# A change to a kernel

A Trainium2 kernel in raw Bass. Each change is traced through the code before it is run; then its result is given, and at the end why.

## The inputs

From the reference program:

~~~python
kernel_name = 'mk_conv_seq_d1_conv_nchw512_e7a863'
_drawn_inputs = setup_inputs
def setup_inputs(seed: int = 0):
    np.random.seed(seed)
    _w = jnp.asarray
    def _rec_inputs():
        import jax
        import jax.numpy as jnp
        _gk = jax.random.key(seed)
        x = -0.0001732 + 1 * jax.random.normal(jax.random.fold_in(_gk, 1), (4, 512, 48, 48), jnp.float32)
        return x
    x = _rec_inputs()
    def _L0_conv_setup():
        import jax, jax.numpy as jnp
        import numpy as np
        import math
        C = 512
        N_HEADS = 8
        N_GROUPS = 32
        EPS = 1e-05
        key = jax.random.key(seed)
        k1, k2, k3 = jax.random.split(key, 3)
        B, H, W = (4, 48, 48)
        x = jax.random.normal(k1, (B, C, H, W), dtype=jnp.float32)
        gn_w = jnp.ones((C,), jnp.float32)
        gn_b = jnp.zeros((C,), jnp.float32)
        qkv_w = jax.random.normal(k2, (3 * C, C), jnp.float32) * (1.0 / math.sqrt(C))
        qkv_b = jnp.zeros((3 * C,), jnp.float32)
        proj_w = jax.random.normal(k3, (C, C), jnp.float32) * (1.0 / math.sqrt(C))
        proj_b = jnp.zeros((C,), jnp.float32)
        return {'x': x, 'gn_w': gn_w, 'gn_b': gn_b, 'qkv_w': qkv_w, 'qkv_b': qkv_b, 'proj_w': proj_w, 'proj_b': proj_b}
    _L0_conv_all = _L0_conv_setup()
    _L0_conv_in = {k: v for k, v in _L0_conv_all.items() if k in ('gn_w', 'gn_b', 'qkv_w', 'qkv_b', 'proj_w', 'proj_b', )}
    del _L0_conv_all
    return {
        "x": x,
        "L0_conv_gn_w": _L0_conv_in["gn_w"],
        "L0_conv_gn_b": _L0_conv_in["gn_b"],
        "L0_conv_qkv_w": _L0_conv_in["qkv_w"],
        "L0_conv_qkv_b": _L0_conv_in["qkv_b"],
        "L0_conv_proj_w": _L0_conv_in["proj_w"],
        "L0_conv_proj_b": _L0_conv_in["proj_b"],
    }
def setup_inputs(seed=0):
    import zlib
    import numpy as np
    out = dict(_drawn_inputs(seed))
    spreads = {'L0_conv_gn_w': (1.0, 0.2),
     'L0_conv_gn_b': (0.0, 0.1),
     'L0_conv_qkv_b': (0.0, 0.1),
     'L0_conv_proj_b': (0.0, 0.1)}
    factors = {}
    for name, (base, spread) in spreads.items():
        noise = np.random.default_rng([zlib.crc32(name.encode()), seed]).standard_normal(out[name].shape)
        drawn = base * np.exp(spread * noise) if base else spread * noise
        out[name] = jnp.asarray(drawn.astype(out[name].dtype))
    for name, factor in factors.items():
        out[name] = (out[name] * factor).astype(out[name].dtype)
    return out
~~~

## The kernel

This version passes the check below. Parts that the changes do not touch are left out, as marked.

~~~python
import concourse.bass as bass
from concourse import mybir
from contextlib import ExitStack
def attention_block_program(nc, x, gn_w, gn_b, wqkv_t, bqk, bv, wproj_t, bproj, att, out):
    fp32 = mybir.dt.float32
    fp32r = mybir.dt.float32r
    ALU = mybir.AluOpType
    ACT = mybir.ActivationFunctionType
    AX = mybir.AxisListType
    B, C, T = x.shape
    H = 8
    D = C // H
    CT = C // 128
# ... lines 14 to 16 left out
    PAIRS = H // 2
    N = 384
    CH = T // N
    QT = N // 128
    KT = T // 128
# ... lines 22 to 28 left out
    VG = KT // 3
# ... lines 30 to 32 left out
    XPARTS = 3
    XW = T // XPARTS
    XITEMS = CT * XPARTS
    PIECES = 4
    FIN_AFTER = 2
    AHEAD = KT + 6
    UNIT_KEYS = (256, 512)
    EARLY_Q = 2
    PROBS_PRIMED = AHEAD + 1
    INNER, LAST = range(2)
    PARTS = 4
    SPREAD = (((0, 0, 2), (1, 2, 4)), ((3, 0, 1), (4, 1, 2), (5, 2, 4)), ((6, 0, 1), (7, 1, 2), (8, 2, 4)))
    LAST_OWN_Q = (((0, 0, 2), (1, 2, 4)), ((3, 0, 2), (4, 2, 4)), ((5, 0, 2), (6, 2, 4)), ((7, 0, 2), (8, 2, 4)))
    FINAL_OWN_Q = (((0, 0, 2), (1, 2, 4)), ((4, 0, 1), (6, 1, 2), (8, 2, 3), (10, 3, 4)),
                   ((12, 0, 1), (14, 1, 2), (16, 2, 3), (18, 3, 4)), ((21, 0, 1), (23, 1, 2), (25, 2, 3), (27, 3, 4)))
    LAST_RUNS = ((13, (1, 1, 2)), (16, (1, 1, 1, 1)),
                 *((r + d, n) for r in (21, 30, 39) for d, n in ((0, (1, 1, 2)), (3, (1, 1, 2)), (6, (2, 2)))),
                 *((r, (2, 2)) for r in (48, 50, 52)))
# ... lines 51 to 56 stand in the diff
    def kind_of(p):
        return LAST if p == PAIRS - 1 else INNER
    def batch_plan(more_batches):
        before, after = ([[] for _ in range(PAIRS * SLOTS)] for _ in range(2))
        def whole(at, s, key):
            at[s].append((key, 0, PARTS))
        for p in range(PAIRS):
            s0, kind = p * SLOTS, kind_of(p)
            own_q = [("q", p, c) for c in range(EARLY_Q, CH)]
            next_k = [("k", p + 1, c) for c in range(CH)]
            next_q = [("q", p + 1, c) for c in range(EARLY_Q)]
            next_v = [("v", p + 1, g) for g in range(VG)]
            if kind == INNER:
                for n, key in enumerate(own_q + next_k + next_q + next_v):
                    for s, a, b in SPREAD[n % 3]:
                        before[s0 + n // 3 * BLOCK_SLOTS + s].append((key, a, b))
            else:
                for key, parts in zip(own_q, LAST_OWN_Q if more_batches else FINAL_OWN_Q):
                    for s, a, b in parts:
                        before[s0 + s].append((key, a, b))
                if more_batches:
                    for key, (s, parts) in zip(next_k + next_q + next_v, LAST_RUNS):
                        done = 0
                        for n in parts:
                            before[s0 + s].append((key, done, done + n))
                            s, done = s + 1, done + n
            if p == PAIRS - 2 and more_batches:
                whole(before, s0 + MEAN_SLOT, ("groupmean", PAIRS, 0))
                whole(before, s0 + VAR_SLOT, ("groupvar", PAIRS, 0))
# ... lines 86 to 89 left out
    def completed(items):
        return [key for key, _, b in items if b == PARTS]
    PLANS = [batch_plan(True), batch_plan(False)]
    TAIL = ("finish", PAIRS - 1, CH - 1)
    def stream_uses(plan):
        before, after = plan
        keys = [k for i in range(PAIRS * SLOTS) for k in completed(before[i] + after[i])] + [TAIL]
        return {k: n for n, k in enumerate(keys)}
    USES = [stream_uses(plan) for plan in PLANS]
    def prep_numbers(keys):
        return {k: n for n, k in enumerate(k for k in keys if k[0] in "qk")}
# ... lines 101 to 117 stand in the diff
    FIRST_UNITS = [k for k in FIRST if k[0] == "aux"]
    def first_count(bank):
        return sum(1 for k, _ in FIRST_USES.values() if k == bank)
    def use(b, last, key):
        return 0, first_count(0) + len(USES[0]) * b + USES[last][key]
    def prep_number(b, last, key):
        return len(FIRST_PREPS) + len(PREPS[0]) * b + PREPS[last][key]
    def unit_at(s, last):
        u = s + AHEAD
# ... lines 127 to 129 left out
    neg_rows = nc.dram_tensor("neg_rows", (2 * QT, 128), fp32, kind="Internal").ap()
    def ends_block(unit):
        _, qt, kc = unit
        return kc == CH - 1 and qt % QT == QT - 1
    def block_of(unit):
        p, qt, _ = unit
        return p * CH + qt // QT
    with ExitStack() as ctx:
        def sb(name, shape, dt=fp32):
            return ctx.enter_context(nc.sbuf_tensor(name, shape, dt))
        def sem(name):
            return ctx.enter_context(nc.semaphore(name))
        q_hi = sb("q_hi", [128, T], fp32r)
        q_lo = sb("q_lo", [128, T], fp32r)
        k_hi = [sb(f"k_hi{i}", [128, T], fp32r) for i in range(2)]
        k_lo = [sb(f"k_lo{i}", [128, T], fp32r) for i in range(2)]
        seeds = [sb(f"seeds{i}", [128, 2 * N]) for i in range(2)]
        xn = sb("xn", [128, CT, T])
        xtile = sb("xtile", [128, XPARTS, XW])
# ... lines 149 to 156 left out
        wq = sb("wq", [128, CT, 128])
        wk = sb("wk", [128, CT, 128])
        wv = sb("wv", [128, CT, 128])
        wproj_hi = sb("wproj_hi", [128, CT, C], fp32r)
        wproj_lo = sb("wproj_lo", [128, CT, C], fp32r)
# ... lines 162 to 164 left out
        groups = sb("groups", [128, 128])
        ones = sb("ones", [128, D])
# ... lines 167 to 169 left out
        bias_q = sb("bias_q", [128, H])
        bias_k = sb("bias_k", [128, H])
        spare = sb("spare", [128, 1])
        warm = sb("warm", [128, 1])
# ... lines 174 to 178 left out
        gw, gb, pb, bvs = cols(0), cols(1), cols(2), cols(3)
        next_a, next_b, res_a, res_b = cols(4), cols(5), cols(6), cols(7)
# ... lines 181 to 183 left out
        def unit_keys(kc):
            start = kc // 2 * sum(UNIT_KEYS) + kc % 2 * UNIT_KEYS[0]
            return slice(start, start + UNIT_KEYS[kc % 2])
        def head(e):
            return slice(e * D, (e + 1) * D)
        def pair_bias(bias, p):
            return bias[:, p % PAIRS * 2:p % PAIRS * 2 + 1]
# ... lines 191 to 198 left out
        att_raw = [four(xtile[:, :, :].rearrange("p a b -> p (a b)")), att_raw1[:, :, :]]
        att_hi = [att_hi0[:, :, :], four(k_hi[last_keys])]
        att_lo = [att_lo0[:, :, :], four(k_lo[last_keys])]
        wproj_full = xtile[:, :, :].rearrange("p a b -> p (a b)")[:, 0:CT * C].rearrange("p (k n) -> p k n", n=C)
        scores = ctx.enter_context(nc.psum_tensor("scores", [128, 2, 2, 512], fp32))
        oacc = ctx.enter_context(nc.psum_tensor("oacc", [128, 512], fp32))
        aux_banks = ctx.enter_context(nc.psum_tensor("aux_banks", [128, 2, 512], fp32))
        pool_bank = ctx.enter_context(nc.psum_tensor("pool_bank", [128, 512], fp32))
        def bank(u):
            k = u[0]
            return pool_bank[:, :] if k == 0 else scores[:, (k - 1) // 2, (k - 1) % 2, :]
        consts_in = sem("consts_in")
        wproj_in = sem("wproj_in")
        wproj_hi_ready = sem("wproj_hi_ready")
        wproj_lo_ready = sem("wproj_lo_ready")
        wq_in = sem("wq_in")
        wk_in = sem("wk_in")
        wv_in = sem("wv_in")
        x_in = [sem(f"x_in{i}") for i in range(XPARTS)]
        x0_in = [sem(f"x0_in{i}") for i in range(CT)]
        consts_made = sem("consts_made")
        masks_filled = sem("masks_filled")
        stats_taken = sem("stats_taken")
        stats_done = sem("stats_done")
        dev_ready = sem("dev_ready")
        root_ready = sem("root_ready")
        coefs_ready = sem("coefs_ready")
        shift_ready = sem("shift_ready")
# ... lines 227 to 232 stand in the diff
        aux_full = sem("aux_full")
        aux_done = sem("aux_done")
        negated = sem("negated")
        neg_ready = sem("neg_ready")
        neg_out = sem("neg_out")
# ... lines 238 to 250 left out
        att_hi_ready = sem("att_hi_ready")
        att_lo_ready = sem("att_lo_ready")
# ... lines 253 to 256 left out
        stored = [sem(f"stored{i}") for i in range(2)]
        block = ctx.enter_context(nc.Block())
        def first_batch(k):
            return k == 0
        def wait_full(engine, u):
# ... lines 262 to 267 stand in the diff
            t = GS * (BLOCK_SLOTS * (j + 1) + FIN_AFTER) + GS
            return [t, t + 1, t + 2, t + 4]
        def pieces_at():
            at = {}
            for p in range(PAIRS):
                for j in range(CH):
                    if (p, j) != (PAIRS - 1, CH - 1):
                        for i, t in enumerate(fin_steps(j)):
                            at.setdefault(p * STEPS + t, []).append((p * CH + j, i))
# ... lines 277 to 284 left out
        STATS_STEPS = {STATS_S0 + STATS_AT + STATS_EVERY * n: n for n in range(XITEMS)}
        NORM_STEPS = {LAST_S0 + NORM_AT + NORM_EVERY * n: n for n in range(XITEMS)}
        @block.sync
        def _(sp):
# ... lines 289 to 292 left out
            def load_x(b, m):
                if m < XITEMS:
                    i, part = m // XPARTS, m % XPARTS
                else:
                    part, i = (m - XITEMS) // CT, (m - XITEMS) % CT
                buf = m % XPARTS
                sp.dma_start(xtile[:, buf, :], x[bass.ds(b, 1), i * 128:(i + 1) * 128, part * XW:(part + 1) * XW]
                             .rearrange("b c t -> (b c) t")).then_inc(x_in[buf], 16)
            def send_max(n, blk):
                par = blk % 2
                sp.wait_ge(neg_ready, n + 1)
                for i in range(4):
                    sp.dma_start(neg_rows[:, 32 * i:32 * (i + 1)],
                                 neg_cols[32 * i:32 * i + 2 * QT, :]).then_inc(neg_out, 16)
                sp.wait_ge(neg_out, 64 * (n + 1))
                if n >= 2:
                    sp.wait_ge(seeded, PRIMED + KT * (n - 1))
                sp.dma_start(seeds[par][:, :], neg_rows.rearrange("r q -> (r q)").partition_broadcast(128))\
                  .then_inc(seeds_in[par], 16)
# ... lines 312 to 315 left out
            def stream(b, last):
                before, _ = PLANS[last]
                nb = b + 1
                for s in range(BSTEPS):
# ... lines 320 to 326 stand in the diff
                        n = STATS_STEPS[s]
                        sp.wait_ge(stats_taken, XITEMS * (b + 1) + n + 1)
# ... lines 329 to 335 stand in the diff
                        blk = block_of(unit)
                        send_max(BLOCKS * b + blk, blk)
                    if s in PUT_AT:
# ... lines 339 to 345 stand in the diff
                        elif blk == BLOCKS - 2:
                            sp.wait_ge(att_out, PRIMED + 16 * (BLOCKS * b + blk + 1))
                            load_next_att(b, 0)
                    if s % GS < GS - 1:
                        continue
                    for key in completed(before[s // GS]):
                        if key == ("q", p, CH - 1) and not (last and p == PAIRS - 1):
                            wait_full(sp, use(b, last, key))
                            load_weights(wq, (p + 1) % PAIRS, 0, wq_in)
                        elif key == ("k", p + 1, CH - 1) and not (last and p >= PAIRS - 2):
                            wait_full(sp, use(b, last, key))
                            load_weights(wk, (p + 2) % PAIRS, D, wk_in)
                        elif key == ("v", p + 1, VG - 1) and not (last and p >= PAIRS - 2):
                            wait_full(sp, use(b, last, key))
                            load_weights(wv, (p + 2) % PAIRS, 2 * D, wv_in)
            def load_att(b, tc):
                i = tc % 2
                sp.dma_start(att_raw[i], att[:, :, chunk(tc)].rearrange("k c t -> c k t")).then_inc(att_back[i], 16)
            def load_next_att(b, tc):
                sp.wait_ge(att_lo_ready, CT * (CH * b + tc + 1))
# ... lines 366 to 386 left out
            for s in (att_out, stored[0], stored[1]):
                sp.sem_inc(s, PRIMED)
            for i in range(CT):
                sp.dma_start(xn[:, i, :], x[0, i * 128:(i + 1) * 128, :]).then_inc(x0_in[i], 16)
            load_weights(wk, 0, D, wk_in)
            load_weights(wq, 0, 0, wq_in)
            for dst, src in ((gw, gn_w), (gb, gn_b), (pb, bproj), (bvs, bv)):
                sp.dma_start(dst, src).then_inc(consts_in, 16)
            for dst, r in ((bias_q, 0), (bias_k, D)):
                for e in range(2):
                    sp.dma_start(dst[head(e), 0:H - e], bqk[r:r + D, e:H]).then_inc(consts_in, 16)
            load_weights(wv, 0, 2 * D, wv_in)
# ... lines 399 to 407 stand in the diff
                projection(b)
            for b in range(B):
                batch(b, b == B - 1)
            for i in range(2):
# ... lines 412 to 415 left out
            for signal in (wq_in, wk_in, wv_in):
                sp.wait_ge(signal, 32 * PAIRS * B)
        @block.tensor
        def _(pe):
            mm = nc.tensor.matmul
            def bank_for(u):
                if u[1] > 0:
                    pe.wait_ge(bank_free[u[0]], u[1])
                return bank(u)
            def filled(ins, u):
                ins.then_inc(bank_full[u[0]], 1)
            def prep(w, c, u, since=0, until=PARTS):
                to = bank(u) if since else bank_for(u)
                for k in range(CT * since // PARTS, CT * until // PARTS):
                    for e in range(2):
                        last = mm(to[head(e), 0:N], w[:, k, head(e)], xn[:, k, chunk(c)],
                                  start=(k == 0), stop=(k == CT - 1))
                if until == PARTS:
                    filled(last, u)
            def v_group(vg, u, since=0, until=PARTS):
                to = bank(u) if since else bank_for(u)
                for n in range(3 * CT * since // PARTS, 3 * CT * until // PARTS):
                    i, k = n // CT, n % CT
                    for half in range(2):
                        t0 = (3 * vg + i) * 128 + half * D
                        last = mm(to[head(half), i * 128:(i + 1) * 128], xn[:, k, t0:t0 + D],
                                  wv[:, k, :], start=(k == 0), stop=(k == CT - 1))
                if until == PARTS:
                    filled(last, u)
            def max_unit(n, p, qt, kc):
                if n > 0:
                    pe.wait_ge(aux_done, n)
                for e in range(2):
                    last = mm(aux_banks[:, e, 0:UNIT_KEYS[kc % 2]], q_hi[head(e), qt * 128:(qt + 1) * 128],
# ... lines 450 to 457 left out
            def finish(b, blk, u):
                pe.wait_ge(added, PRIMED + ADDS * (BLOCKS * b + blk + 1))
                to = bank_for(u)
# ... lines 461 to 464 left out
            def make_scores(s, b):
# ... lines 466 to 470 left out
                for n, (ks, qs) in enumerate(((k_hi[par], q_hi), (k_lo[par], q_hi), (k_hi[par], q_lo))):
                    for e in range(2):
                        last = mm(slot[:, e, :], ks[head(e), keys], qs[head(e), queries],
                                  start=False, stop=(n == 2), skip_group_check=True)
                last.then_inc(scores_full, 1)
            def open_banks():
                for slot in range(2):
                    for e in range(2):
                        last = mm(scores[:, slot, e, 0:N], k_hi[0][head(e), 0:128], q_hi[head(e), chunk(0)],
                                  start=True, stop=True)
                last.then_inc(banks_opened, 1)
            def make_pv(s, b, last):
                p, t = s // STEPS, s % STEPS
                kt = t % KT
                if t == 0 and p > 0:
                    wait_free(pe, use(b, last, ("v", p, VG - 1)))
# ... lines 487 to 489 left out
                for e in range(2):
                    ins = mm(oacc[head(e), 0:N], vals[p % 2][:, kt, head(e)],
                             prob(s)[:, e * N:(e + 1) * N], start=(kt == 0), stop=(kt == KT - 1))
                ins.then_inc(pv_done, 1)
            def unit_of_step(s, b, last):
# ... lines 495 to 497 left out
                p, qt, kc = unit
                if kc == 0 and qt % QT == 0:
                    if qt == 0:
                        wait_free(pe, use(b, last, ("k", p, CH - 1)))
                    wait_free(pe, use(b, last, ("q", p, qt // QT)))
                max_unit(AHEAD + BSTEPS * b + s, p, qt, kc)
            def behind(key, since, until, b, last):
# ... lines 505 to 507 left out
                if kind == "q":
                    if since == 0:
                        pe.wait_ge(wq_in, 32 * (pairs + 1))
                    prep(wq, i, u, since, until)
                elif kind == "k":
# ... lines 513 to 519 stand in the diff
                        pe.wait_ge(wv_in, 32 * (pairs + 1))
                    v_group(i, u, since, until)
                elif kind == "finish":
                    finish(b, p * CH + i, u)
                elif kind == "groupmean":
# ... lines 525 to 527 left out
            def stream(b, last):
                before, after = PLANS[last]
                for i in range(PAIRS * SLOTS):
# ... lines 531 to 535 left out
                    for key, since, until in before[i]:
                        behind(key, since, until, b, last)
# ... lines 538 to 540 left out
                    for key, since, until in after[i]:
                        behind(key, since, until, b, last)
                make_pv(BSTEPS - 2, b, last)
                make_pv(BSTEPS - 1, b, last)
            def projection(b, last):
                pe.wait_ge(wproj_lo_ready, 1)
                for tc in range(CH):
                    i = tc % 2
                    if tc == 2:
                        finish(b, BLOCKS - 1, use(b, last, TAIL))
                        if not last:
                            wait_free(pe, use(b, last, ("v", PAIRS, VG - 1)))
                    for low in range(2):
                        pe.wait_ge(att_lo_ready if low else att_hi_ready, CT * (CH * b + tc + 1))
                        products = ([(wproj_hi, att_lo[i])] if low
                                    else [(wproj_hi, att_hi[i]), (wproj_lo, att_hi[i])])
                        for ot in range(CT):
                            n = tc * CT + ot
                            if not low and n >= 4:
                                pe.wait_ge(proj_saved, PRIMED + PJ * b + n - 3)
                            for w, a in products:
                                for k in range(CT):
                                    ins = mm(scores[:, n // 2 % 2, n % 2, 0:N], w[:, k, ot * 128:(ot + 1) * 128],
                                             a[:, k, :], start=(not low and w is wproj_hi and k == 0),
# ... lines 565 to 597 stand in the diff
                    if i == 0:
                        wait_free(pe, FIRST_USES["k", 0, j])
                    max_unit(units, 0, i, j)
                    units += 1
            for k in range(FIRST_BANKS):
                pe.wait_ge(bank_free[k], first_count(k))
# ... lines 604 to 610 left out
        def _(act):
            a = nc.scalar.activation
            def high_part(dst, c, bias, u):
                wait_full(act, u)
                a(dst[:, chunk(c)], bank(u)[:, 0:N], ACT.Identity, bias=bias).then_inc(hi_ready, 1)
            def v_group(dst, vg, u):
                wait_full(act, u)
                a(dst[:, 3 * vg:3 * vg + 3, :], bank(u)[:, 0:3 * 128].rearrange("p (t c) -> p t c", c=128),
                  ACT.Copy).then_inc(bank_free[u[0]], 1)
# ... lines 620 to 622 left out
            def normalize(n, k):
                part, i = n // CT, n % CT
                to = xn[:, i, part * XW:(part + 1) * XW]
                tile = to
                if not first_batch(k):
                    tile = xtile[:, n % XPARTS, :]
                    act.wait_ge(x_in[n % XPARTS], 16 * (2 * CT * (k - 1) + (XITEMS + n) // XPARTS + 1))
                act.wait_ge(coefs_ready, k + 1)
                a(to, tile, ACT.Identity, scale=next_a[:, i:i + 1], bias=next_b[:, i:i + 1]).then_inc(xn_ready, 1)
            def save_o(b, blk):
                act.wait_ge(pv_done, PRIMED + BSTEPS * b + KT * (blk + 1))
                act.wait_ge(o_normed, PRIMED + BLOCKS * b + blk)
                a(o_raw[:, :], oacc[:, 0:N], ACT.Copy).then_inc(o_saved, 1)
# ... lines 636 to 643 stand in the diff
                if s == RING // 2:
                    for i in range(2):
                        act.wait_ge(stored[i], PRIMED + 16 * (CH // 2) * b)
                if s >= RING:
                    gone = s - RING
# ... lines 649 to 651 left out
                a(prob(s).rearrange("p (h n) -> p h n", n=N), scores[:, s % 2, :, 0:N], ACT.Exp,
                  scale=SCALE).then_inc(probs_ready, 1)
            def seed(s, b, since=None):
# ... lines 655 to 657 left out
                if s < 2:
                    act.wait_ge(banks_opened, 1)
                    act.wait_ge(proj_saved, since)
                else:
                    act.wait_ge(probs_ready, PROBS_PRIMED + BSTEPS * b + s - 1)
                a(scores[:, s % 2, :, 0:N], seeds[blk % 2][:, :].rearrange("p (e n) -> p e n", n=N),
                  ACT.Copy).then_inc(seeded, 1)
            def behind(key, b, last):
                kind, p, i = key
                u = use(b, last, key)
                if kind == "q":
                    high_part(q_hi, i, pair_bias(bias_q, p), u)
                elif kind == "k":
                    high_part(k_hi[p % 2], i, pair_bias(bias_k, p), u)
                elif kind == "v":
                    v_group(vals[p % 2], i, u)
                elif kind == "groupvar":
                    sqrt(u)
            def stream(b, last):
                before, after = PLANS[last]
                for i in range(PAIRS * SLOTS):
# ... lines 679 to 682 left out
                    for key in completed(before[i]):
# ... lines 684 to 686 left out
                    for key in completed(after[i]):
                        behind(key, b, last)
                    for s in range(GS * i, GS * i + GS):
                        if s in NORM_STEPS and not last:
                            if NORM_STEPS[s] == 0:
                                wait_full(act, use(b, last, ("q", PAIRS - 1, CH - 1)))
                            normalize(NORM_STEPS[s], b + 1)
# ... lines 694 to 697 left out
            def projection(b, last):
                att_high(b, 1)
                act.wait_ge(res_coefs_ready, b + 1)
                for n in range(PJ):
# ... lines 702 to 706 left out
                    a(proj_sb[:, n % 8, :], scores[:, n // 2 % 2, n % 2, 0:N], ACT.Identity,
                      bias=res_b[:, n % CT:n % CT + 1]).then_inc(proj_saved, 1)
# ... lines 709 to 711 left out
                        seed(0, b + 1, PRIMED + PJ * b + n + 1)
                    if n == PJ - 1 and not last:
                        seed(1, b + 1, PRIMED + PJ * b + n + 1)
            act.sem_inc(probs_ready, PROBS_PRIMED)
            for s in (o_saved, proj_saved, seeded):
# ... lines 717 to 724 stand in the diff
                    high_part(q_hi, j, pair_bias(bias_q, 0), u)
                elif kind == "k":
                    high_part(k_hi[0], j, pair_bias(bias_k, 0), u)
                elif kind == "v":
                    v_group(vals[0], j, u)
                    if j == 0:
# ... lines 731 to 740 stand in the diff
                batch(b, b == B - 1)
        @block.vector
        def _(dve):
            v = nc.vector
            NORM_LINKS = 7
            def low_part(hi, lo, c, bias, u, n):
                dve.wait_ge(hi_ready, n + 1)
                v.scalar_tensor_tensor(lo[:, chunk(c)], bank(u)[:, 0:N], bias, hi[:, chunk(c)].bitcast(fp32),
                                       ALU.add, ALU.subtract).then_inc(bank_free[u[0]], 1)
            def unit_max(n, qt, kc, rows_negated):
                dve.wait_ge(aux_full, n + 1)
                if kc == 0 and qt % QT == 0 and rows_negated is not None:
                    dve.wait_ge(neg_ready, rows_negated)
                v.tensor_reduce(maxima[:, :, qt, kc], aux_banks[:, :, 0:UNIT_KEYS[kc % 2]], AX.X, ALU.max)\
                    .then_inc(aux_done, 1)
            def negate_max(j, n, sent):
                dve.wait_ge(aux_done, n)
                v.tensor_reduce(neg_max[:, 0:2 * QT].rearrange("p (e t) -> p e t", t=QT),
                                maxima[:, :, QT * j:QT * (j + 1), :], AX.X, ALU.max, negate=True)\
# ... lines 760 to 766 left out
            def take_stats(n, k):
                i, part = n // XPARTS, n % XPARTS
                if first_batch(k):
                    tile = xn[:, i, part * XW:(part + 1) * XW]
                    if part == 0:
                        dve.wait_ge(x0_in[i], 16)
                else:
                    tile = xtile[:, part, :]
                    dve.wait_ge(x_in[part], 16 * (2 * CT * (k - 1) + i + 1))
                if part == 0 and (i or not first_batch(k)):
                    dve.wait_ge(stats_done, CT * k + i)
                for c in range(2):
                    last = v.bn_stats(stats[:, 2 * part + c, :], tile[:, c * N:(c + 1) * N])
                last.then_inc(stats_taken, 1)
                if part == XPARTS - 1:
                    dve.wait_ge(stats_taken, XPARTS * (CT * k + i + 1))
# ... lines 783 to 787 left out
            def deviations(k, u):
                at = NORM_LINKS * k
                wait_full(dve, u)
                if not first_batch(k):
                    dve.wait_ge(coefs_ready, k)
                v.tensor_tensor(dev, meanvar[:, :, 0], bank(u)[:, 0:CT], ALU.subtract)
                v.tensor_copy(gmean, bank(u)[:, 0:CT]).then_inc(bank_free[u[0]], 1)
                wait_free(dve, u)
                link(v.tensor_tensor(inv, dev, dev, ALU.mult), at + 1)
                v.tensor_tensor(tmp, inv, meanvar[:, :, 1], ALU.add).then_inc(dev_ready, 1)
            def group_variance(u):
                wait_full(dve, u)
                v.tensor_scalar_add(gvar, bank(u)[:, 0:CT], EPS).then_inc(bank_free[u[0]], 1)
            def coefs(k, part):
                at = NORM_LINKS * k + 1
                if 0 < part < COEF_PARTS - 1:
                    dve.wait_ge(chain, at + part)
# ... lines 805 to 808 left out
                elif part == 1:
                    v.tensor_tensor(tmp, inv, inv, ALU.mult).then_inc(chain, 1)
                elif part == 2:
                    v.tensor_tensor(tmp, tmp, gvar, ALU.mult).then_inc(chain, 1)
                elif part == 3:
                    v.tensor_scalar(tmp, tmp, -0.5, 1.5, ALU.mult, ALU.add).then_inc(chain, 1)
                elif part == 4:
                    v.tensor_tensor(inv, inv, tmp, ALU.mult).then_inc(chain, 1)
                elif part == 5:
                    if not first_batch(k):
                        dve.wait_ge(res_coefs_ready, k)
                    v.tensor_tensor(next_a, inv, gw, ALU.mult).then_inc(chain, 1)
                elif part == 6:
                    v.tensor_tensor(tmp, gmean, next_a, ALU.mult).then_inc(shift_ready, 1)
                else:
                    dve.wait_ge(shift_ready, k + 1)
                    v.tensor_tensor(next_b, gb, tmp, ALU.subtract).then_inc(coefs_ready, 1)
            def take_recip(b, blk, u, piece):
                n = BLOCKS * b + blk
                if piece == 0:
                    wait_full(dve, u)
                    dve.wait_ge(cols_ready, PRIMED + n)
                    v.transpose(turned[:, :], bank(u)[:, 0:N]).then_inc(bank_free[u[0]], 1)
                elif piece == 1:
# ... lines 833 to 836 left out
                elif piece == 2:
# ... lines 838 to 842 left out
                else:
                    dve.wait_ge(recip_ready, PRIMED + n + 1)
                    dve.wait_ge(o_saved, PRIMED + n + 1)
                    dve.wait_ge(att_out, PRIMED + 16 * n)
                    v.tensor_tensor(o_norm[:, :], o_raw[:, :], recip[:, :], ALU.mult).then_inc(o_normed, 1)
# ... lines 848 to 855 stand in the diff
                    return
                p, qt, kc = unit
                rows = CH * (PAIRS * b + p) + qt // QT
                unit_max(AHEAD + BSTEPS * b + s, qt, kc, rows)
                if ends_block(unit):
                    negate_max(qt // QT, units_done(b, s), rows)
            def behind(key, b, last):
                kind, p, i = key
                u = use(b, last, key)
                if kind == "q":
                    low_part(q_hi, q_lo, i, pair_bias(bias_q, p), u, prep_number(b, last, key))
                elif kind == "k":
                    low_part(k_hi[p % 2], k_lo[p % 2], i, pair_bias(bias_k, p), u,
                             prep_number(b, last, key))
                elif kind == "groupmean":
                    deviations(b + 1, u)
                elif kind == "groupvar":
                    group_variance(u)
            def low_parts(items):
                return [key for key in completed(items) if key[0] in "qk"]
            def stream(b, last):
                before, _ = PLANS[last]
                for i in range(PAIRS * SLOTS + 1):
                    for s in range(GS * i, min(GS * i + GS, BSTEPS)):
# ... lines 880 to 883 left out
                        for blk, piece in PIECES_AT.get(s, ()):
# ... lines 885 to 890 left out
                    else:
                        for key in completed(before[i]):
# ... lines 893 to 899 left out
            def projection(b, last):
                att_low(b, 1)
                for n in range(PJ):
                    tc, ot = n // CT, n % CT
                    i = tc % 2
                    if (tc, ot) == (2, 0):
                        for piece in range(PIECES):
                            take_recip(b, BLOCKS - 1, use(b, last, TAIL), piece)
                    if ot == 0 and 0 < tc < CH - 1:
                        att_low(b, tc + 1)
                    if ot == 0:
                        dve.wait_ge(xres_in[i], 16 * (CH // 2 * b + tc // 2 + 1))
                    dve.wait_ge(proj_saved, PRIMED + PJ * b + n + 1)
                    tile = xres(i)[:, ot, :]
                    v.scalar_tensor_tensor(tile, tile, res_a[:, ot:ot + 1], proj_sb[:, n % 8, :],
                                           ALU.mult, ALU.add).then_inc(out_ready, 1)
            for s in (o_normed, out_ready, cols_ready, recip_ready):
                dve.sem_inc(s, PRIMED)
            v.memset(ones[:, :], 1.0).then_inc(consts_made, 1)
            v.memset(neg_max[:, :], 0.0).then_inc(consts_made, 1)
            for n in range(XITEMS):
                take_stats(n, 0)
            deviations(0, FIRST_USES["groupmean", 0, 0])
            group_variance(FIRST_USES["groupvar", 0, 0])
# ... lines 924 to 952 stand in the diff
                projection(b, last)
            for b in range(B):
                batch(b, b == B - 1)
        @block.gpsimd
        def _(pool):
            gp = nc.gpsimd
            def add(s, b):
# ... lines 960 to 964 left out
                if kt == 1:
                    if blk >= 2:
                        pool.wait_ge(o_normed, PRIMED + BLOCKS * b + blk - 1)
                    gp.tensor_tensor(acc, prob(s - 1), prob(s), ALU.add).then_inc(added, 1)
                else:
                    pool.wait_ge(added, PRIMED + ADDS * (BLOCKS * b + blk) + kt - 1)
                    gp.tensor_tensor(acc, acc, prob(s), ALU.add).then_inc(added, 1)
            pool.sem_inc(added, PRIMED)
            gp.memset(groups[:, :], 1.0 / GROUP).then_inc(masks_filled, 1)
            pool.wait_ge(masks_filled, 1)
            gv = groups[:, :].rearrange("p (g c) -> p g c", c=GROUP)
# ... lines 976 to 979 left out
            gp.affine_select(out=gv, in_=gv, compare_op=ALU.is_ge, fill=0.0, base=GROUP - 1,
                             pattern=[[GROUP, 128 // GROUP], [0, GROUP]], channel_multiplier=-1)\
              .then_inc(consts_made, 2)
            def batch(b):
                pool.wait_ge(o_normed, PRIMED + BLOCKS * b)
                for s in range(BSTEPS):
                    add(s, b)
            for b in range(B):
                batch(b)
def kernel(**inputs):
# ... lines 990 to 994 left out
    B, C, HH, WW = x.shape
    H, CT = 8, C // 128
    D = C // H
# ... lines 998 to 1019 left out
~~~

## The check

Each version is built for the chip and then run in the instruction-level simulator with its race detector on. The run must end, and the outputs must be finite and agree with the reference within bounds. A version can fail by a data race, a semaphore race, a deadlock, NaN or inf, wrong values, a read of memory that it has not written, or a refusal by the build. The simulator fills memory that was never written with NaN and refuses most reads of bytes that still belong to an earlier tile.

## Change 1, to the kernel above

~~~diff
--- before.py
+++ after.py
@@ -51,6 +51,7 @@
     STATS_AT, STATS_EVERY = 30, 2
     MEAN_SLOT, VAR_SLOT, COEF_SLOT = 29, 38, 41
     COEF_PARTS = 8
+    SHARE = 2
     NORM_AT, NORM_EVERY = 18, 2
     COEF_SLOTS = [(PAIRS - 2) * SLOTS + COEF_SLOT + n for n in range(COEF_PARTS)]
     SPLIT_AT = 43
@@ -101,17 +102,20 @@
     PREPS = [prep_numbers(uses) for uses in USES]
     FIRST_BANKS = 5
     def first_order():
-        order = [("groupmean", 0, 0), ("groupvar", 0, 0), ("bias", 0, 0), ("k", 0, 0), ("q", 0, 0)]
-        for kc in range(CH):
-            if kc + 1 < CH:
-                order.append(("k", 0, kc + 1))
-            order.append(("aux", 0, kc))
-            order.append(("v", 0, kc))
-            order += [("aux", qt, kc) for qt in range(1, QT)]
-        for c in range(1, EARLY_Q):
-            order.append(("q", 0, c))
-        return order + [("aux", u // CH, u % CH) for u in range(QT * CH, AHEAD)]
-    FIRST = first_order()
+        def quarters(kind, *cs):
+            return [((kind, 0, c), a, a + 1) for c in cs for a in range(PARTS)]
+        between = (quarters("k", 2, 3) + quarters("v", 0) + quarters("k", 4, 5) + quarters("v", 1) +
+                   quarters("q", *range(1, EARLY_Q)) + quarters("v", *range(2, VG)))
+        units = [("aux", qt, kc) for kc in range(CH) for qt in range(QT)]
+        units += [("aux", u // CH, u % CH) for u in range(QT * CH, AHEAD)]
+        order = [(key, 0, PARTS) for key in (("groupmean", 0, 0), ("groupvar", 0, 0), ("k", 0, 0), ("q", 0, 0),
+                                             ("k", 0, 1))]
+        for n, key in enumerate(units):
+            order.append((key, 0, PARTS))
+            order += between[2 * n:2 * n + 2]
+        return order
+    FIRST_ITEMS = first_order()
+    FIRST = completed(FIRST_ITEMS)
     FIRST_USES = {k: (n % FIRST_BANKS, n // FIRST_BANKS)
                   for n, k in enumerate(k for k in FIRST if k[0] != "aux")}
     FIRST_PREPS = prep_numbers(FIRST_USES)
@@ -227,6 +231,7 @@
         res_coefs_ready = sem("res_coefs_ready")
         chain = sem("chain")
         xn_ready = sem("xn_ready")
+        xn_first = sem("xn_first")
         bank_full = [sem(f"bank_full{i}") for i in range(FIRST_BANKS)]
         bank_free = [sem(f"bank_free{i}") for i in range(FIRST_BANKS)]
         hi_ready = sem("hi_ready")
@@ -262,6 +267,8 @@
             engine.wait_ge(bank_full[u[0]], u[1] + 1)
         def wait_free(engine, u):
             engine.wait_ge(bank_free[u[0]], u[1] + 1)
+        def scaled(b):
+            return XITEMS * b + XPARTS * SHARE
         def units_done(b, s):
             return AHEAD + BSTEPS * b + s + 1
         def fin_steps(j):
@@ -320,7 +327,7 @@
                     p, t = s // STEPS, s % STEPS
                     kind = kind_of(p)
                     if s == STATS_S0 and not last:
-                        sp.wait_ge(xn_ready, XITEMS * (b + 1))
+                        sp.wait_ge(xn_ready, scaled(b))
                         for m in range(XPARTS):
                             load_x(nb, m)
                     if s in STATS_STEPS and not last:
@@ -329,7 +336,7 @@
                         load_x(nb, n + XPARTS)
                     if s in NORM_STEPS and not last and NORM_STEPS[s] + XPARTS < XITEMS:
                         n = NORM_STEPS[s]
-                        sp.wait_ge(xn_ready, XITEMS * (b + 1) + n + 1)
+                        sp.wait_ge(xn_ready, scaled(b) + n + 1)
                         load_x(nb, XITEMS + n + XPARTS)
                     unit = unit_at(s, last)
                     if unit is not None and ends_block(unit):
@@ -339,7 +346,7 @@
                         blk = PUT_AT[s]
                         put_block(b, blk)
                         if blk == BLOCKS - 4:
-                            sp.wait_ge(xn_ready, XITEMS * (b + 1 if last else b + 2))
+                            sp.wait_ge(xn_ready, scaled(b if last else b + 1))
                             sp.wait_ge(att_out, PRIMED + 16 * (BLOCKS * b + blk + 1))
                             load_att(b, 0)
                             load_att(b, 1)
@@ -399,9 +406,9 @@
             sp.dma_start(wproj_full, wproj_t.rearrange("(k c) n -> c k n", c=128)).then_inc(wproj_in, 16)
             wait_full(sp, FIRST_USES["k", 0, CH - 1])
             load_weights(wk, 1, D, wk_in)
+            send_max(0, 0)
             wait_full(sp, FIRST_USES["v", 0, VG - 1])
             load_weights(wv, 1, 2 * D, wv_in)
-            send_max(0, 0)
             sp.wait_ge(wproj_lo_ready, 1)
             def batch(b, last):
                 stream(b, last)
@@ -513,7 +520,7 @@
                     if since == 0:
                         pe.wait_ge(wk_in, 32 * (pairs + 1))
                     if p == PAIRS and i % 2 == 0:
-                        pe.wait_ge(xn_ready, XITEMS * (b + 1) + CT * (i // 2 + 1))
+                        pe.wait_ge(xn_ready, scaled(b) + CT * (i // 2 + 1))
                     prep(wk, i, u, since, until)
                 elif kind == "v":
                     if since == 0:
@@ -565,33 +572,34 @@
                                              stop=(low == 1 and k == CT - 1))
                             if low:
                                 ins.then_inc(proj_full, 1)
+            def keep_busy(n):
+                for _ in range(n):
+                    mm(aux_banks[:, 0, 0:128], groups[:, :], groups[:, :], start=True, stop=True)
+            def tiles_made(part):
+                pe.wait_ge(xn_ready, SHARE * (part + 1))
+                pe.wait_ge(xn_first, (CT - SHARE) * (part + 1))
             pe.sem_inc(pv_done, PRIMED)
             pe.wait_ge(consts_made, 4)
             units = 0
-            for key in FIRST:
+            keep_busy(40)
+            for key, since, until in FIRST_ITEMS:
                 kind, i, j = key
                 u = FIRST_USES.get(key)
                 if kind == "groupmean":
                     group_mean(0, u)
                 elif kind == "groupvar":
                     group_var(0, u)
-                elif kind == "bias":
-                    pe.wait_ge(wproj_in, 16)
-                    pe.wait_ge(consts_in, 128)
-                    to = bank_for(u)
-                    for ot in range(CT):
-                        for k in range(CT):
-                            last = mm(to[:, ot:ot + 1], wproj_full[:, k, ot * 128:(ot + 1) * 128], bvs[:, k:k + 1],
-                                      start=(k == 0), stop=(k == CT - 1))
-                    filled(last, u)
+                    keep_busy(14)
                 elif kind in ("q", "k"):
-                    pe.wait_ge(wq_in if kind == "q" else wk_in, 32)
-                    pe.wait_ge(xn_ready, CT * (j // 2 + 1))
-                    prep(wq if kind == "q" else wk, j, u)
+                    if since == 0:
+                        pe.wait_ge(wq_in if kind == "q" else wk_in, 32)
+                        tiles_made(j // 2)
+                    prep(wq if kind == "q" else wk, j, u, since, until)
                 elif kind == "v":
-                    pe.wait_ge(wv_in, 32)
-                    pe.wait_ge(xn_ready, CT * (j // 2 + 1))
-                    v_group(j, u)
+                    if since == 0:
+                        pe.wait_ge(wv_in, 32)
+                        tiles_made(j // 2)
+                    v_group(j, u, since, until)
                 else:
                     if j == 0 and i % QT == 0:
                         wait_free(pe, FIRST_USES["q", 0, i // QT])
@@ -636,8 +644,9 @@
             def att_high(b, tc, rows=slice(0, CT)):
                 i = tc % 2
                 act.wait_ge(att_back[i], 16 * (CH // 2 * b + tc // 2 + 1))
-                a(att_hi[i][:, rows, :], att_raw[i][:, rows, :], ACT.Copy)\
-                    .then_inc(att_hi_ready, rows.stop - rows.start)
+                for k in range(rows.start, rows.stop):
+                    a(att_hi[i][:, k, :], att_raw[i][:, k, :], ACT.Identity, bias=bvs[:, k:k + 1])\
+                        .then_inc(att_hi_ready, 1)
             def exponentials(s, b):
                 if s == 0:
                     act.wait_ge(out_ready, PRIMED + PJ * b)
@@ -717,8 +726,11 @@
                 act.sem_inc(s, PRIMED)
             sqrt(FIRST_USES["groupvar", 0, 0])
             for n in range(XITEMS):
-                normalize(n, 0)
+                if n % CT < SHARE:
+                    normalize(n, 0)
             act.wait_ge(consts_in, 128)
+            act.wait_ge(consts_made, 4)
+            a(warm[:, :], ones[:, 0:1], ACT.Exp)
             for kind, i, j in FIRST:
                 u = FIRST_USES.get((kind, i, j))
                 if kind == "q":
@@ -731,10 +743,10 @@
                         act.wait_ge(wproj_in, 16)
                         a(wproj_hi[:, :, :], wproj_full, ACT.Copy).then_inc(wproj_hi_ready, 1)
             def batch(b, last):
-                a(warm[:, :], ones[:, 0:1], ACT.Exp)
+                if b > 0:
+                    a(warm[:, :], ones[:, 0:1], ACT.Exp)
                 stream(b, last)
                 projection(b, last)
-            act.wait_ge(consts_made, 4)
             for s in range(2):
                 seed(s, 0, PRIMED)
             for b in range(B):
@@ -848,8 +860,10 @@
             def att_low(b, tc, rows=slice(0, CT)):
                 i = tc % 2
                 dve.wait_ge(att_hi_ready, CT * (CH * b + tc) + rows.stop)
-                v.tensor_tensor(att_lo[i][:, rows, :], att_raw[i][:, rows, :], att_hi[i][:, rows, :].bitcast(fp32),
-                                ALU.subtract).then_inc(att_lo_ready, rows.stop - rows.start)
+                for k in range(rows.start, rows.stop):
+                    v.scalar_tensor_tensor(att_lo[i][:, k, :], att_raw[i][:, k, :], bvs[:, k:k + 1],
+                                           att_hi[i][:, k, :].bitcast(fp32), ALU.add, ALU.subtract)\
+                        .then_inc(att_lo_ready, 1)
             def unit_of_step(s, b, last):
                 unit = unit_at(s, last)
                 if unit is None:
@@ -924,29 +938,43 @@
             dve.wait_ge(consts_in, 128)
             for part in range(COEF_PARTS):
                 coefs(0, part)
-            u = FIRST_USES["bias", 0, 0]
-            wait_full(dve, u)
-            v.tensor_tensor(pb, pb, bank(u)[:, 0:CT], ALU.add).then_inc(bank_free[u[0]], 1)
+            dve.wait_ge(coefs_ready, 1)
+            for n in range(XITEMS):
+                part, i = n // CT, n % CT
+                if i >= SHARE:
+                    tile = xn[:, i, part * XW:(part + 1) * XW]
+                    v.tensor_scalar(tile, tile, next_a[:, i:i + 1], next_b[:, i:i + 1], ALU.mult, ALU.add)\
+                        .then_inc(xn_first, 1)
+            def first_low(kind, j):
+                u, n = FIRST_USES[kind, 0, j], FIRST_PREPS[kind, 0, j]
+                if kind == "q":
+                    low_part(q_hi, q_lo, j, pair_bias(bias_q, 0), u, n)
+                else:
+                    low_part(k_hi[0], k_lo[0], j, pair_bias(bias_k, 0), u, n)
             units = 0
+            waiting = []
             for kind, i, j in FIRST:
-                u = FIRST_USES.get((kind, i, j))
-                if kind == "q":
-                    low_part(q_hi, q_lo, j, pair_bias(bias_q, 0), u, FIRST_PREPS[kind, i, j])
-                elif kind == "k":
-                    low_part(k_hi[0], k_lo[0], j, pair_bias(bias_k, 0), u, FIRST_PREPS[kind, i, j])
+                if kind in ("q", "k"):
+                    waiting.append((kind, j))
                 elif kind == "aux":
+                    if units == 0:
+                        for key in waiting:
+                            first_low(*key)
+                        waiting = []
                     unit_max(units, i, j, None)
                     units += 1
+                    for key in waiting:
+                        first_low(*key)
+                    waiting = []
                     if units == QT * CH:
                         negate_max(0, units, None)
-            dve.wait_ge(wproj_hi_ready, 1)
-            v.tensor_tensor(wproj_lo[:, :, :], wproj_full, wproj_hi[:, :, :].bitcast(fp32),
-                            ALU.subtract).then_inc(wproj_lo_ready, 1)
+                        dve.wait_ge(wproj_hi_ready, 1)
+                        v.tensor_tensor(wproj_lo[:, :, :], wproj_full, wproj_hi[:, :, :].bitcast(fp32),
+                                        ALU.subtract).then_inc(wproj_lo_ready, 1)
             def batch(b, last):
                 dve.wait_ge(coefs_ready, b + 1)
                 dve.wait_ge(out_ready, PRIMED + PJ * b)
                 dve.wait_ge(proj_saved, PRIMED + PJ * b)
-                wait_free(dve, FIRST_USES["bias", 0, 0])
                 v.tensor_copy(res_a, next_a)
                 v.tensor_tensor(res_b, next_b, pb, ALU.add).then_inc(res_coefs_ready, 1)
                 stream(b, last)
~~~

### Trace

1. The hunks, in order.
 - A constant `SHARE = 2`.
 - `first_order` now yields `(key, a, b)` items with quarters of k, v and q between units. The "bias" key is gone. `FIRST = completed(FIRST_ITEMS)`.
 - A semaphore `xn_first` and a helper `scaled(b)`.
 - Three SP waits on `xn_ready` and one PE wait are rebased on `scaled`.
 - SP's `send_max(0, 0)` moves ahead of the v5 wait.
 - PE gains `keep_busy` (writes `aux_banks[:, 0, 0:128]`), `tiles_made` and quartered `prep`/`v_group`. The bias matmuls go.
 - ACT: `att_high` is per row with bias `bvs`. First normalization covers `n % CT < SHARE` only. `warm` and the `consts_made` wait move earlier.
 - DVE: `att_low` is per row. It scales xn rows 2 and 3, reorders low parts, moves `wproj_lo` into the loop, and drops the `pb` update with its wait.

2. Sizes. C=512 and T=2304, so CT=4, CH=6, QT=3, KT=18, VG=6, AHEAD=24, XW=768, XITEMS=12. `between` has 8+4+8+4+4+16 = 44 items. There are 18+6 = 24 units, taking up to 48 items, so no quarter is dropped. Completion points after unit n: k2 at 1, k3 at 3, v0 at 5, k4 at 7, k5 at 9, v1 at 11, q1 at 13, v2 to v5 at 15, 17, 19, 21. `completed` keeps items whose b equals 4, hence each key once; it is defined above its new use.

3. Banks. The uses in order are gm0, gv1, k0 2, q0 3, k1 4, k2 0, k3 1, v0 2, k4 3, k5 4, v1 0, q1 1, v2 2, v3 3, v4 4, v5 0. Totals are 4, 3, 3, 3, 3. `first_count` is computed from `FIRST_USES`, so `use` and the final `pe.wait_ge(bank_free[k], first_count(k))` follow. Each use frees once: q and k by DVE, v by ACT, gm and gv by DVE. The removed bias use takes its free with it, and both `FIRST_USES["bias", 0, 0]` lookups are deleted.

4. Does splitting a group break accumulation? `to = bank(u) if since else bank_for(u)` waits only on the first quarter. For prep, quarter a covers k=a, with `start=(k == 0)`. Between quarters only max units run, in `aux_banks`, and at most one split key is open at a time. For v, three n per quarter keep the same order 0..11. No `start` falls into an open group's bank on that group's partitions.

5. Do units meet their keys? Unit 6 is kc=2, keys 768 to 1024, inside k2, and waits on k2's free. Unit 9 is kc=3, keys 1024 to 1536, needing k2 and k3. Unit 12 needs k4 and unit 15 needs k5. Unit 18 is qt=3, kc=0, waiting on q1, whose quarters ended at unit 13.
 DVE side: k0, q0 and k1 are done before unit 0. k2 enters `waiting` before unit 2 and is done just after that max; k3 after unit 4, k4 after 8, k5 after 10, q1 after 14. Each precedes the unit that waits for it, so no cycle appears. Nothing stays in `waiting`, since q1 is the last q/k key and units follow it.

6. Prep numbers: k0=0, q0=1, k1=2, k2=3, k3=4, k4=5, k5=6, q1=7. ACT walks FIRST in the same order, so `hi_ready >= n + 1` names the right high part. The length is 8, matching the later offset.

7. Bank reuse against DVE's later position. v1 needs `bank_free[0] >= 2` (k2, freed after unit 2), at unit 10. q1 needs k3's free (after unit 4), at unit 12. v3 needs k4's, v4 needs k5's; both are long done. k3 reuses gv's bank, which DVE's `group_variance` reads. k3's first quarter waits for `xn_ready`, incremented by normalizations that wait on `coefs_ready`, behind the root. That read is ordered.

8. First scaling. ACT does i=0,1 and DVE i=2,3, both part by part. `tiles_made(part)` waits for 2(part+1) on each, and each counter has one in-order producer. Chunk j lies in part j//2. DVE's two pointer scalars are fp32 `[128,1]`. `next_a` is guarded by part 6's chain wait and `next_b` by `dve.wait_ge(coefs_ready, 1)`, which is the wait the Trainium skill requires for a same-engine read-after-write on VectorE. The in-place operand overlaps itself exactly, not partially, so the two-port warning does not bite. DVE's own stats reads are finished before the coefficients.

9. `xn_ready` bookkeeping. Batch 0 gives 6, later batches 12. `scaled(b)` = 12b+6 is the count once batch b's tiles exist. SP at STATS: old 12(b+1), now 12b+6. NORM: +n+1. `load_att`: last b=3 gives 42 = 6+36, reached. PE for the next batch waits scaled(b)+4(i//2+1), up to 12b+18. Left-out lines might name `xn_ready`; none is visible.

10. `keep_busy`. It reads `groups` after `consts_made >= 4`, of which the pool's final 2 come from the last `affine_select`. Its output has no reader, and it runs only before unit 0. Matmuls complete in program order, so unit 0's `start` overwrites. Output is 128 fp32 columns in one bank.

11. Value bias. Softmax rows sum to one, so adding `bvs` to att equals the removed product into `pb`. The removed matmul contracted `wproj_full[:, k, ...]` with `bvs[:, k:k+1]`; the projection pairs `w[:, k, ...]` with `a[:, k, :]`, so row k takes column k. High part is round(raw+bv), low part is (raw+bv)−high: both use the same sum. ACT and DVE each waited `consts_in` 128 earlier (8 DMAs of 16). Increments are now 1 per row, the same totals. All SBUF operands start at partition 0.

12. `wproj`. ACT copies high after v0, and DVE waits `wproj_hi_ready` after unit 17, having already incremented `aux_done` 18 and issued the negation, so PE's unit 18 moves on. SP issued the wproj DMA before any of this. SP's `send_max` needs `neg_ready` 1, which comes before that DVE wait; v5 needs nothing from SP. xtile is overwritten only after `sp.wait_ge(wproj_lo_ready, 1)`, and the PE reader that needed `wproj_in` is gone.

13. `warm` reads `ones` after `consts_made` 4. `res_b` reads `pb`, now written only by the DMA that DVE waited for. The dropped `wait_free` protected only the removed write.

14. Weighing: no fault was found on the printed lines. The riskiest new access is DVE's in-place scaling of xn rows that PE then reads, closed by `pe.wait_ge(xn_first, (CT - SHARE) * (part + 1))`. The remaining doubt lies in left-out lines around `att_high` callers and the unit loop. The forecast is a pass.

Verdict before the run: it passes the check (chance of passing: 88 in 100).

### Result

The version passed the check. It also gave the right result on a Trainium2 chip.

## Why change 1 passed

A near version failed with a semaphore race:

~~~text
SemaphoreRace: Activation (I-30400) increments semaphore 124:xn_ready from 6 to 12 and is not ordered after PE (I-1530)'s wait for it >= 2, which can be met by Activation (I-30388) (incremented it to 1), Activation (I-30390) (incremented it to 2) and also by this update: on hardware the wait may pass after either.
~~~

From that version to this one:

~~~diff
--- before.py
+++ after.py
@@ -268,4 +268,6 @@
         def wait_free(engine, u):
             engine.wait_ge(bank_free[u[0]], u[1] + 1)
+        def scaled(b):
+            return XITEMS * b + XPARTS * SHARE
         def units_done(b, s):
             return AHEAD + BSTEPS * b + s + 1
@@ -326,5 +328,5 @@
                     kind = kind_of(p)
                     if s == STATS_S0 and not last:
-                        sp.wait_ge(xn_ready, XITEMS * (b + 1))
+                        sp.wait_ge(xn_ready, scaled(b))
                         for m in range(XPARTS):
                             load_x(nb, m)
@@ -335,5 +337,5 @@
                     if s in NORM_STEPS and not last and NORM_STEPS[s] + XPARTS < XITEMS:
                         n = NORM_STEPS[s]
-                        sp.wait_ge(xn_ready, XITEMS * (b + 1) + n + 1)
+                        sp.wait_ge(xn_ready, scaled(b) + n + 1)
                         load_x(nb, XITEMS + n + XPARTS)
                     unit = unit_at(s, last)
@@ -345,5 +347,5 @@
                         put_block(b, blk)
                         if blk == BLOCKS - 4:
-                            sp.wait_ge(xn_ready, XITEMS * (b + 1 if last else b + 2))
+                            sp.wait_ge(xn_ready, scaled(b if last else b + 1))
                             sp.wait_ge(att_out, PRIMED + 16 * (BLOCKS * b + blk + 1))
                             load_att(b, 0)
@@ -519,5 +521,5 @@
                         pe.wait_ge(wk_in, 32 * (pairs + 1))
                     if p == PAIRS and i % 2 == 0:
-                        pe.wait_ge(xn_ready, XITEMS * (b + 1) + CT * (i // 2 + 1))
+                        pe.wait_ge(xn_ready, scaled(b) + CT * (i // 2 + 1))
                     prep(wk, i, u, since, until)
                 elif kind == "v":
@@ -727,6 +729,4 @@
                 if n % CT < SHARE:
                     normalize(n, 0)
-            act.wait_ge(xn_first, XPARTS * (CT - SHARE))
-            act.sem_inc(xn_ready, XPARTS * (CT - SHARE))
             act.wait_ge(consts_in, 128)
             act.wait_ge(consts_made, 4)
~~~

The riskiest change is splitting the first scaling of `xn` between ACT and DVE. PE's guard must prove that both shares of a part are written, and each counter here counts only one engine's completed writes.

`tiles_made` waits for `xn_ready` at 2, 4 and 6 and for `xn_first` at 2, 4 and 6. ACT alone raises `xn_ready`, on each `normalize` activation; DVE alone raises `xn_first`, on each scaling instruction.

The near version also ran `act.sem_inc(xn_ready, XPARTS * (CT - SHARE))`, a jump of 6. `act.wait_ge(xn_first, XPARTS * (CT - SHARE))` orders that jump after DVE's work, but neither after PE's wait nor after the two ACT increments that the wait counts. The message says PE's wait for 2 can be met either by the two ACT increments to 1 and 2 or by this update from 6 to 12. That PE wait is likely `tiles_made(0)`.

The deciding rule lies behind the message: for a `>=` wait, an increment that the wait does not count but that could stand in for a counted one must be ordered after that wait or after the increments that the wait counts. The Trainium skill's PSUM page adds that the sequencer waits only for its engine's prior instructions to be dispatched, not to complete; in the near version no wait or drain put the `sem_inc` behind ACT's own `normalize` activations, so an early jump on the chip could let PE read unscaled `xn` (not run).

This version drops the jump. `scaled(b)`, which is 12b + 6, rebases the four waits: SP's at `STATS_S0`, in `NORM_STEPS` and before `load_att`, and PE's for the next batch's k, up to 12b + 18.

The trace in hindsight. Step 8 decided it: "each counter has one in-order producer" is what the near version's bulk increment spoiled. Step 9 recounts correctly: 6 after the first batch's scaling, 12 more per batch, 42 at the last.

Step 12 is false in "v5 needs nothing from SP": PE waits for `wv_in` at 32 before each first v quarter, and SP feeds it. The conclusion stands, since `load_weights(wv, 0, 2 * D, wv_in)` is issued before the moved `send_max(0, 0)`.

Step 7's order behind the root, step 9's remark on unseen `xn_ready` uses and step 12's `neg_ready` order lean on left-out lines. The pass settles the trace's closing doubts about `att_high` callers and the unit loop for the simulator; the chip's right result is separate evidence.

To carry over. When a producer's work is split between two engines, check that each semaphore is raised only by its own engine's completing instructions, or that any bulk catch-up increment is ordered after each wait that does not count it or after the increments that such a wait counts. Then recompute every later threshold on the reduced counter.
